# A change to a kernel

A Trainium2 kernel in raw Bass. Each change is traced through the code before it is run; then its result is given, and at the end why.

## The inputs

From the reference program:

~~~python
kernel_name = 'mk_perceiver_d4_seqx_r4_8d9d63'
~~~

The reference program's inputs, by name, type and shape:

~~~text
x: float32 [16, 64, 256]
ctx_1024: float32 [16, 1601, 256]
mask_Bx1x1xS2_fk0: float32 [16, 1, 1, 1601]
mask_BxS2_ik0: int32 [16, 1601]
L0_xattn_Wq: float32 [256, 256]
L0_xattn_bq: float32 [256]
L0_xattn_Wk: float32 [256, 256]
L0_xattn_bk: float32 [256]
L0_xattn_Wv: float32 [256, 256]
L0_xattn_bv: float32 [256]
L0_xattn_Wo: float32 [256, 256]
L0_xattn_bo: float32 [256]
L0_attn_qkv_w: float32 [768, 256]
L0_attn_proj_w: float32 [256, 256]
L0_attn_proj_b: float32 [256]
L0_attn_slopes: float32 [16]
L0_ffn_gate_w: float32 [64, 256]
L0_ffn_gate_bias: float32 [64]
L0_ffn_Wg: float32 [64, 176, 256]
L0_ffn_Wu: float32 [64, 176, 256]
L0_ffn_Wd: float32 [64, 256, 176]
L0_ffn_Sg: float32 [352, 256]
L0_ffn_Su: float32 [352, 256]
L0_ffn_Sd: float32 [256, 352]
L1_xattn_Wq: float32 [256, 256]
L1_xattn_bq: float32 [256]
L1_xattn_Wk: float32 [256, 256]
L1_xattn_bk: float32 [256]
L1_xattn_Wv: float32 [256, 256]
L1_xattn_bv: float32 [256]
L1_xattn_Wo: float32 [256, 256]
L1_xattn_bo: float32 [256]
L1_attn_Wq: float32 [256, 1024]
L1_attn_Wk: float32 [256, 1024]
L1_attn_Wv: float32 [256, 1024]
L1_attn_Wo: float32 [1024, 256]
L1_ffn_fast_b: float32 [16, 16]
L1_ffn_w_fc: float32 [1024, 256]
L1_ffn_w_proj: float32 [256, 1024]
L1_ffn_u: float32 [1024, 16]
L1_ffn_v: float32 [16, 256]
L1_ffn_gate: float32 []
L2_xattn_Wq: float32 [256, 256]
L2_xattn_bq: float32 [256]
L2_xattn_Wk: float32 [256, 256]
L2_xattn_bk: float32 [256]
L2_xattn_Wv: float32 [256, 256]
L2_xattn_bv: float32 [256]
L2_xattn_Wh: float32 [256, 256]
L2_xattn_bh: float32 [256]
L2_attn_lower_bound: float32 [256]
L2_attn_W_in: float32 [256, 768]
L2_attn_b_in: float32 [768]
L2_attn_W_out: float32 [256, 256]
L2_attn_b_out: float32 [256]
L2_attn_gamma: float32 [256]
L2_attn_beta: float32 [256]
L2_ffn_router_w: float32 [256, 14]
L2_ffn_w1: float32 [14, 256, 512]
L2_ffn_b1: float32 [14, 512]
L2_ffn_w2: float32 [14, 512, 256]
L2_ffn_b2: float32 [14, 256]
L3_xattn_Wq: float32 [256, 256]
L3_xattn_bq: float32 [256]
L3_xattn_Wk: float32 [256, 256]
L3_xattn_bk: float32 [256]
L3_xattn_Wv: float32 [256, 256]
L3_xattn_bv: float32 [256]
L3_xattn_Wo: float32 [256, 256]
L3_xattn_bo: float32 [256]
L3_attn_Wq: float32 [256, 256]
L3_attn_bq: float32 [256]
L3_attn_Wk: float32 [256, 256]
L3_attn_bk: float32 [256]
L3_attn_Wv: float32 [256, 256]
L3_attn_bv: float32 [256]
L3_ffn_W1: float32 [1024, 256]
L3_ffn_b1: float32 [1024]
L3_ffn_W2: float32 [256, 1024]
L3_ffn_b2: float32 [256]
L3_ffn_scale: float32 []
~~~

## The kernel

This version passes the check below. Parts that the changes do not touch are left out, as marked.

~~~python
from collections import namedtuple
from contextlib import ExitStack, contextmanager
import numpy as np
import concourse.bass as bass
from concourse import mybir
F32 = mybir.dt.float32
I32 = mybir.dt.int32
F32R = mybir.dt.float32r
ALU = mybir.AluOpType
ACT = mybir.ActivationFunctionType
AX = mybir.AxisListType
P = 128
B, S, D = 16, 64, 256
TOK = B * S
TILES = TOK // P
# ... lines 16 to 25 left out
def stage(nc, names):
    sems = [nc.alloc_semaphore(f"{n}_{nc.next_id()}") for n in names.split()]
# ... lines 28 to 32 left out
def spread(ap, shape):
    return ap.to_broadcast(list(shape))
class Net:
    def __init__(self, nc, dram, ctx):
        self.nc, self.dram = nc, dram
        self.ctx = ctx
        self.x = self.sb("x_tok", [P, TILES, D])
        self.xnT = self.sb("xnT", [P, KC, TOK])
        self.actT = self.sb("actT", [P, KC, TOK])
# ... lines 42 to 48 left out
        self.qT = self.sb("qT", [P, KC, TOK])
# ... lines 50 to 53 left out
        whole = [ctx.enter_context(nc.psum_tensor(f"banks{i}", [P, 2048], F32)) for i in range(2)]
# ... lines 55 to 57 left out
    def eight_chunks(self, name):
        narrow = self.actT
        with self.nc.sbuf_tensor(name, [P, 8, TOK], F32) as self.actT:
            yield
        self.actT = narrow
    def sb(self, name, shape, dt=F32, ctx=None):
        return (ctx or self.ctx).enter_context(self.nc.sbuf_tensor(name, shape, dt))
# ... lines 65 to 142 left out
def refresh(net, tag, add=None, query=None, xn=None):
    nc, d = net.nc, net.dram
    names = ("made biased added stats_ready var_ready std_ready rstd_ready xn_ready turned taken wq_in mask_in q_full "
             "bias_scaled q_ready m_full m_high m_low stored")
    with ExitStack() as mem, stage(nc, names) as (
            block, made, biased, added, stats_ready, var_ready, std_ready, rstd_ready, xn_ready, turned, taken, wq_in,
            mask_in, q_full, bias_scaled, q_ready, m_full, m_high, m_low, stored):
# ... lines 150 to 170 left out
        if query:
            @block.sync
            def _(sp):
# ... lines 174 to 178 left out
                if mask:
                    sp.wait_ge(m_high, 1)
                    sp.wait_ge(m_low, 1)
                    sp.dma_start(query.m_rows, m_parts[:].bitcast(F32)).then_inc(stored, 16)
                    sp.wait_ge(stored, 16)
# ... lines 184 to 222 left out
        def _(dve):
            for t in range(TILES + 1):
# ... lines 225 to 243 left out
                if mask and t == MASK_AT:
# ... lines 245 to 247 left out
                    else:
                        nc.vector.tensor_scalar(m[:], m[:].bitcast(I32), 0.0, -3e38, ALU.is_equal, ALU.mult).then_inc(m_full, 1)
# ... lines 250 to 284 left out
def cross_attention(net, tag, wk, bk, wv, bv, qT, m_rows, ahead):
# ... lines 286 to 299 left out
    with ExitStack() as mem, stage(nc, names) as (
# ... lines 301 to 364 left out
        def _(sp):
            def load_context(b, k):
                sp.dma_start(staged(b, k), d["ctxT"][bass.ds(b, 1), k].rearrange("o p n -> p (o n)")).then_inc(raw_in[k], 16)
            def load_masks(b, u):
                rows = m_rows[bass.ds(b, 1)].rearrange("o r n -> r (o n)")
# ... lines 370 to 408 left out
        def _(pe):
# ... lines 410 to 426 left out
            def scores(b, u, c, g):
# ... lines 428 to 432 left out
                shift = nm[:, c].unsqueeze(1)
# ... lines 434 to 551 left out
        def _(dve):
# ... lines 553 to 579 left out
            def take_v(b, u, n, bank):
                lo, hi = VALUE_TILES[n]
                dve.wait_ge(v_full, VALUES * b + n + 1)
                for t in range(lo, hi):
                    w = P if t < KEY_TILES - 1 else LAST_KEYS
                    heads = v[0:w, u, t].rearrange("p (h x f) -> p h x f", x=3, f=16)[:, :, 0:3:2]
                    ins = nc.vector.tensor_tensor(
                        heads, bank[0:w, (t - lo) * D:(t - lo + 1) * D].rearrange("p (h e f) -> p h e f", e=2, f=16),
                        bvb[0:w].rearrange("p (h e f) -> p h e f", e=2, f=16), ALU.add)
                ins.then_inc(v_taken, 1)
            def divide(b, bank):
# ... lines 591 to 594 left out
                nc.vector.tensor_tensor(net.actT[:, 0:KC, bass.ds(b * S, S)], num[:], rec[:], ALU.mult).then_inc(out_ready, 1)
            def take_q(b, u):
                for e in range(2):
                    nc.vector.tensor_scalar(qb[:, u, :, e * S:(e + 1) * S], qT[:, :, bass.ds(b * S, S)],
# ... lines 599 to 673 left out
def self_attention(net, tag, width, chunks, wts, extra_bias, ahead):
    with ExitStack() as mem:
        F = chunks * P
        qT = net.sb(tag + "_qT", [P, chunks, TOK], ctx=mem)
        kT = net.sb(tag + "_kT", [P, chunks, TOK], ctx=mem)
# ... lines 679 to 725 left out
def rotary_moved(net, tag, chunks, wts, outs):
# ... lines 727 to 732 left out
    with ExitStack() as mem, stage(nc, names) as (
# ... lines 734 to 736 left out
        raw = net.sb(tag + "_raw", [P, RING, TOK], ctx=mem)
        swap = net.sb(tag + "_swap", [P, RING, TOK], ctx=mem)
        part = net.sb(tag + "_part", [P, RING, 2, TOK], ctx=mem)
        def by_batch(a):
            return a.rearrange("p (b s) -> p b s", s=S)
        def table(r):
# ... lines 743 to 778 left out
        def _(dve):
            dve.wait_ge(tab_in, 16)
            for n in range(len(UNITS) + 1):
                if n < len(UNITS):
# ... lines 783 to 785 left out
                    nc.vector.tensor_tensor(by_batch(part[:, n % RING, 0]), by_batch(raw[:, n % RING]), table(0),
                                            ALU.mult).then_inc(multiplied, 1)
                if n:
                    m = n - 1
                    dve.wait_ge(swapped[m % RING], 16 * BLOCKS * (m // RING + 1))
                    nc.vector.tensor_tensor(by_batch(part[:, m % RING, 1]), by_batch(swap[:, m % RING]), table(1),
# ... lines 792 to 798 left out
def attend_pairs(net, tag, width, chunks, wv, extra_bias, qT, kT, ahead):
# ... lines 800 to 805 left out
    with ExitStack() as mem, stage(nc, names) as (
# ... lines 807 to 819 left out
        if extra_bias == "alibi":
            slopes = net.sb(tag + "_slopes", [P, HEADS], ctx=mem)
            bias = net.sb(tag + "_bias", [P, HEADS, S], ctx=mem)
            qm = net.sb(tag + "_qm", [P, 2, chunks, TOK], ctx=mem)
# ... lines 824 to 826 left out
        def place(h):
# ... lines 828 to 830 left out
        def per_head(a):
            return spread(a.unsqueeze(2), (P, HEADS, S))
# ... lines 833 to 841 left out
        def _(pe):
            def scores(n):
# ... lines 844 to 847 left out
                for h in range(HEADS):
                    j, at = place(h)
# ... lines 850 to 910 left out
        def _(dve):
            def shift_scores(n):
# ... lines 913 to 920 left out
                else:
                    nc.vector.scalar_tensor_tensor(sc[:, u], net.ps[0].rearrange("p (h s) -> p h s", s=S), 0.125,
                                                   spread(dist[:].unsqueeze(1), (P, HEADS, S)), ALU.mult,
# ... lines 924 to 933 left out
            def divide(n):
# ... lines 935 to 938 left out
                scale = rs[:, n % 2].rearrange("p (i o) -> p o i", o=2).unsqueeze(3)
# ... lines 940 to 942 left out
            if extra_bias == "alibi":
                nc.vector.tensor_tensor(bias[:], spread(dist[:].unsqueeze(1), (P, HEADS, S)), per_head(slopes[:]),
# ... lines 945 to 978 left out
def causal_attention(net, tag):
# ... lines 980 to 982 left out
    with ExitStack() as mem, stage(nc, names) as (
# ... lines 984 to 990 left out
        qk = net.sb(tag + "_qk", [P, 2, KC, TOK], ctx=mem)
# ... lines 992 to 1125 left out
def rank_below(nc, dve, link, gt, eq, vals, tri, rank, n):
    shape = (P, TILES * n * n)
    for t in range(TILES):
        a = spread(vals[:, t, :].unsqueeze(1), (P, n, n))
        b = spread(vals[:, t, :].unsqueeze(2), (P, n, n))
        nc.vector.tensor_tensor(gt[:, t], a, b, ALU.is_gt)
        link(nc.vector.tensor_tensor(eq[:, t], a, b, ALU.is_equal))
# ... lines 1133 to 1137 left out
def route_groups(net, tag, score, left):
    nc, d = net.nc, net.dram
    E, G, K = 64, 8, 8
    with ExitStack() as mem, stage(nc, "w_in logits sig chain rw_ready") as (
# ... lines 1142 to 1151 left out
        best = net.sb(tag + "_best", [P, TILES, K], ctx=mem)
        tot = net.sb(tag + "_tot", [P, TILES], ctx=mem)
        @block.sync
        def _(sp):
            sp.dma_start(w[:], d["gate_wT"].rearrange("(c p) n -> p c n", p=P)).then_inc(w_in, 16)
            sp.dma_start(gb[:], spread(d["gate_bias"], (P, E))).then_inc(w_in, 16)
            sp.dma_start(tri[:], spread(d["tri8"].unsqueeze(0), (P, G, G))).then_inc(w_in, 16)
# ... lines 1159 to 1171 left out
        def _(dve):
            done = [0]
            def link(ins):
                done[0] += 1
                ins.then_inc(chain, 1)
                dve.wait_ge(chain, done[0])
            dve.wait_ge(w_in, 48)
            dve.wait_ge(sig, 1)
            link(nc.vector.tensor_tensor(choice[:], score[:], spread(gb[:].unsqueeze(1), (P, TILES, E)), ALU.add))
            for t in range(TILES):
                for g in range(G):
                    ins = nc.vector.max(top[:, t, g], choice[:, t, g * 8:(g + 1) * 8])
            link(ins)
# ... lines 1185 to 1187 left out
            link(nc.vector.tensor_tensor(choice[:].rearrange("p t (g e) -> p (t g) e", g=G),
                                         choice[:].rearrange("p t (g e) -> p (t g) e", g=G),
                                         spread(gs[:].rearrange("p t g -> p (t g)").unsqueeze(2), (P, TILES * G, 8)),
                                         ALU.mult))
            for t in range(TILES):
                ins = nc.vector.max(best[:, t], choice[:, t])
            link(ins)
            for t in range(TILES):
                ins = nc.vector.match_replace(left[:, t], best[:, t], choice[:, t], -3e38)
            link(ins)
            link(nc.vector.tensor_scalar(left[:], left[:], -3e38, None, ALU.is_equal))
            link(nc.vector.tensor_tensor(score[:], score[:], left[:], ALU.mult))
            link(nc.vector.tensor_reduce(tot[:], score[:], AX.X, ALU.add))
            link(nc.vector.tensor_scalar(tot[:], tot[:], 1e-20, None, ALU.add))
            link(nc.vector.reciprocal(tot[:], tot[:]))
            link(nc.vector.tensor_tensor(score[:], score[:], spread(tot[:].unsqueeze(2), (P, TILES, E)), ALU.mult))
            nc.vector.tensor_scalar(score[:], score[:], 2.5, None, ALU.mult).then_inc(rw_ready, 1)
            dve.wait_ge(rw_ready, 1)
def routed_experts(net, tag, xn, score, mask, x_rows, y_rows):
    nc, d = net.nc, net.dram
    E, K = 64, 8
    GU, HID = 352, 88
    WIDTH = KC * GU + 2 * D
    SLOTS = 7
    X_RING, Y_RING, BACK = 8, 8, 4
    PAIRED = TILES * K
    SHARED = 2 * TILES
    UNITS = SHARED + ROUTED_TILES
    names = ("const_in shared_in rows_out counted totals_ready chain owner_ready owner_turned tiles_known ones_made ones_used index_known "
             "gu_full silu_done h_ready turned xT_ready h_turned hT_ready down_done shared_added y_ready weighted added "
             + " ".join(f"w_in{s}" for s in range(SLOTS)) + " " + " ".join(f"x_in{s}" for s in range(X_RING)) + " "
             + " ".join(f"stored{s}" for s in range(Y_RING)) + " " + " ".join(f"back{r}" for r in range(BACK)))
    with ExitStack() as mem, stage(nc, names) as (
            block, const_in, shared_in, rows_out, counted, totals_ready, chain, owner_ready, owner_turned, tiles_known, ones_made,
            ones_used, index_known, gu_full, silu_done, h_ready, turned, xT_ready, h_turned, hT_ready, down_done, shared_added, y_ready,
            weighted, added, *sems):
        w_in, sems = sems[:SLOTS], sems[SLOTS:]
        x_in, sems = sems[:X_RING], sems[X_RING:]
        stored, back = sems[:Y_RING], sems[Y_RING:]
        before = net.sb(tag + "_before", [P, P], ctx=mem)
        const = net.sb(tag + "_const", [P, 9], ctx=mem)
        pre = net.sb(tag + "_pre", [P, TILES + 1, E], ctx=mem)
        steps = net.sb(tag + "_steps", [P, E, 8], ctx=mem)
        need = net.sb(tag + "_need", [P, E], ctx=mem)
        sums = net.sb(tag + "_sums", [P, 2, 2 * E], ctx=mem)
        base = net.sb(tag + "_base", [P, E], ctx=mem)
        begun = net.sb(tag + "_begun", [P, E], ctx=mem)
        owner = net.sb(tag + "_owner", [P, 1], ctx=mem)
        owner_i = net.sb(tag + "_owneri", [1, P], I32, ctx=mem)
        spot = net.sb(tag + "_spot", [P, TILES, E], ctx=mem)
# ... lines 1238 to 1247 stand in the diff
        ws = net.sb(tag + "_ws", [P, 2, WIDTH], ctx=mem)
        w = net.sb(tag + "_w", [P, SLOTS, WIDTH], ctx=mem)
        xt = net.sb(tag + "_xt", [P, X_RING, D], ctx=mem)
        xT = net.sb(tag + "_xT", [P, 2, KC, P], ctx=mem)
        g = net.sb(tag + "_g", [P, 2, 2 * HID], ctx=mem)
        h = net.sb(tag + "_h", [P, 2, 2 * HID], ctx=mem)
        hT = net.sb(tag + "_hT", [HID, 2, 2, P], ctx=mem)
        y = net.sb(tag + "_y", [P, Y_RING, D], ctx=mem)
        yt = net.sb(tag + "_yt", [P, BACK, K, D], ctx=mem)
        edges, iota = const[:, 0:8], const[:, 8:9]
        x_ps, gu_ps = [net.bank(0), net.bank(1)], [net.bank(2), net.bank(3)]
        h_ps, y_ps = [net.bank(4), net.bank(5)], [net.bank(6), net.bank(7)]
        cum, count = net.bank(0), net.bank(1)
        table = net.bank(0)[:, 0:P]
        def weights(n):
            return ws[:, n % 2] if n < SHARED else w[:, (n - SHARED) % SLOTS]
        def output(n):
            return n // 2 if n < SHARED else TILES + n - SHARED
        def uses(ring, s):
            return (ROUTED_TILES - s + ring - 1) // ring
        @block.sync
        def _(sp):
            def load_weights(j):
                e = sp.value_load(owner_i[0:1, j:j + 1], min_val=0, max_val=E - 1)
                sp.dma_start(w[:, j % SLOTS], d["L0_pack"][bass.ds(e, 1)].rearrange("o p n -> p (o n)")).then_inc(w_in[j % SLOTS], 16)
            sp.dma_start(before[:], d["before"]).then_inc(const_in, 16)
            sp.dma_start(const[:], d["sort_rows"]).then_inc(const_in, 16)
            sp.dma_start(pair[:], d["pair_rows"]).then_inc(const_in, 16)
            sp.dma_start(ws[:], d["L0_shared"].rearrange("s p n -> p s n")).then_inc(shared_in, 16)
            sp.dma_start(x_rows.rearrange("(t p) n -> p t n", p=P), xn[:]).then_inc(rows_out, 16)
            sp.wait_ge(tiles_known, 1)
            for j in range(SLOTS):
                load_weights(j)
            for j in range(SLOTS, ROUTED_TILES):
                sp.wait_ge(down_done, SHARED + j - SLOTS + 1)
                load_weights(j)
            for s in range(Y_RING):
                sp.wait_ge(stored[s], 16 * uses(Y_RING, s))
            for t in range(TILES):
                if t >= BACK:
                    sp.wait_ge(added, K * (t - BACK + 2 - t % 2))
                rows = y_rows[t * P * K:(t + 1) * P * K, :].rearrange("(p k) n -> p (k n)", p=P)
                sp.dma_start(yt[:, t % BACK].rearrange("p k n -> p (k n)"), rows).then_inc(back[t % BACK], 16)
        @block.gpsimd
        def _(pool):
            def gather(j):
# ... lines 1294 to 1305 stand in the diff
            for j in range(X_RING):
                gather(j)
            for j in range(ROUTED_TILES):
                if j + X_RING < ROUTED_TILES:
                    gather(j + X_RING)
                scatter(j)
        @block.tensor
        def _(pe):
            def turn(n):
                j = n - SHARED
                pe.wait_ge(x_in[j % X_RING], 16 * (j // X_RING + 1))
                if j >= 2:
                    pe.wait_ge(xT_ready, j - 1)
                for c in range(KC):
                    last = nc.tensor.transpose(x_ps[j % 2][:, c * P:(c + 1) * P], xt[:, j % X_RING, c * P:(c + 1) * P], net.ident[:])
                last.then_inc(turned, 1)
            def gate_up(n):
                j = n - SHARED
                if j >= 0:
                    pe.wait_ge(w_in[j % SLOTS], 16 * (j // SLOTS + 1))
                    pe.wait_ge(xT_ready, j + 1)
                if n >= 2:
                    pe.wait_ge(h_ready, n - 1)
                for k in range(KC):
                    x = net.xnT[:, k, (n // 2) * P:(n // 2 + 1) * P] if j < 0 else xT[:, j % 2, k]
                    last = nc.tensor.matmul(gu_ps[n % 2][:, 0:GU], x, weights(n)[:, k * GU:(k + 1) * GU], start=(k == 0),
                                            stop=(k == KC - 1))
                last.then_inc(gu_full, 1)
            def turn_hidden(n):
                pe.wait_ge(h_ready, n + 1)
                if n >= 2:
                    pe.wait_ge(hT_ready, n - 1)
                for i in range(2):
                    last = nc.tensor.transpose(h_ps[n % 2][0:HID, i * P:(i + 1) * P], h[:, n % 2, i * HID:(i + 1) * HID], net.ident[:])
                last.then_inc(h_turned, 1)
# ... lines 1341 to 1354 left out
            def index(t):
                pe.wait_ge(ones_made, 2 * t + 2)
                for k in range(K):
                    last = nc.tensor.matmul(table, of_row[:, t % 2, k], of_tile[:, t % 2, k], start=(t == k == 0),
                                            stop=(t == TILES - 1 and k == K - 1))
# ... lines 1360 to 1379 left out
        def _(dve):
            done = [0]
            def link(ins):
                done[0] += 1
                ins.then_inc(chain, 1)
                dve.wait_ge(chain, done[0])
            nc.vector.memset(pre[:, 0], 0.0).then_inc(totals_ready, 1)
            nc.vector.memset(sums[:], 0.0).then_inc(totals_ready, 1)
            dve.wait_ge(totals_ready, 2)
            dve.wait_ge(counted, 1)
            for t in range(TILES):
                link(nc.vector.tensor_tensor(pre[:, t + 1], pre[:, t], count[:, t * E:(t + 1) * E], ALU.add))
            dve.wait_ge(const_in, 48)
            link(nc.vector.tensor_tensor(steps[:], spread(pre[:, TILES].unsqueeze(2), (P, E, 8)),
                                         spread(edges.unsqueeze(1), (P, E, 8)), ALU.is_gt))
            link(nc.vector.tensor_reduce(need[:], steps[:], AX.X, ALU.add))
            link(nc.vector.tensor_copy(sums[:, 0, E:], need[:]))
            for s in range(6):
                a, b = sums[:, s % 2], sums[:, 1 - s % 2]
                link(nc.vector.tensor_tensor(b[:, E:], a[:, E:], a[:, E - (1 << s):2 * E - (1 << s)], ALU.add))
            link(nc.vector.tensor_tensor(base[:], sums[:, 0, E:], need[:], ALU.subtract))
            link(nc.vector.tensor_scalar(begun[:], base[:], iota, None, ALU.is_le))
            nc.vector.tensor_reduce(owner[:], begun[:], AX.X, ALU.add).then_inc(owner_ready, 1)
            link(nc.vector.tensor_tensor(spot[:], cum.rearrange("p (t e) -> p t e", e=E), pre[:, 0:TILES], ALU.add))
            link(nc.vector.tensor_scalar(base[:], base[:], float(P), 1.0, ALU.mult, ALU.add))
            link(nc.vector.tensor_tensor(spot[:], spot[:], spread(base[:].unsqueeze(1), (P, TILES, E)), ALU.add))
            link(nc.vector.tensor_tensor(spot[:], spot[:], mask[:], ALU.mult))
            for t in range(TILES):
                ins = nc.vector.max(slot[:, t], spot[:, t])
            link(ins)
            link(nc.vector.tensor_scalar(slot_i[:, 0], slot[:].rearrange("p t k -> p (t k)"), -1.0, None, ALU.add))
            nc.vector.tensor_scalar(slot_i[:, 1], slot_i[:, 0], 7, None, ALU.logical_shift_right).then_inc(chain, 1)
            link_two = nc.vector.tensor_scalar(slot_i[:, 2], slot_i[:, 0], P - 1, None, ALU.bitwise_and)
            done[0] += 1
            link(link_two)
            link(nc.vector.tensor_copy(place[:], slot_i[:, 1:3]))
            dve.wait_ge(owner_turned, 1)
            nc.vector.tensor_scalar(owner_i[:], count[0:1, 0:P], -1.0, None, ALU.add).then_inc(tiles_known, 1)
            def ones(t):
                if t >= 2:
# ... lines 1420 to 1435 stand in the diff
                if j >= 2:
                    dve.wait_ge(gu_full, n - 1)
                nc.vector.tensor_copy(xT[:, j % 2], x_ps[j % 2][:, 0:D].rearrange("p (c n) -> p c n", c=KC)).then_inc(xT_ready, 1)
            def multiply(n):
                dve.wait_ge(silu_done, n + 1)
                if n >= 2:
                    dve.wait_ge(h_turned, n - 1)
                nc.vector.tensor_tensor(h[:, n % 2], g[:, n % 2], gu_ps[n % 2][:, 2 * HID:GU], ALU.mult).then_inc(h_ready, 1)
            def take_output(n):
                o = output(n)
                dve.wait_ge(down_done, n + 1)
                if n < SHARED:
                    nc.vector.tensor_tensor(net.x[:, o], net.x[:, o], y_ps[o % 2][:, 0:D], ALU.add).then_inc(shared_added, 1)
                    return
                j = n - SHARED
                if j >= Y_RING:
                    dve.wait_ge(stored[j % Y_RING], 16 * (j // Y_RING))
                nc.vector.tensor_copy(y[:, j % Y_RING], y_ps[o % 2][:, 0:D]).then_inc(y_ready, 1)
            def find_weights(t):
                u = t % 2
                link(nc.vector.tensor_tensor(eq[:, u], spread(spot[:, t].unsqueeze(1), (P, K, E)),
                                             spread(slot[:, t].unsqueeze(2), (P, K, E)), ALU.is_equal))
                link(nc.vector.tensor_tensor(eq[:, u], eq[:, u], spread(score[:, t].unsqueeze(1), (P, K, E)), ALU.mult))
                nc.vector.tensor_reduce(weight[:, t], eq[:, u], AX.X, ALU.add).then_inc(weighted, 1)
            for n in range(-3, UNITS):
                if SHARED <= n + 3 < UNITS:
                    take_rows(n + 3)
                if 0 <= n + 2 < TILES:
                    ones(n + 2)
                if n + 2 == TILES:
                    index()
                if 0 <= n + 2 < UNITS:
                    multiply(n + 2)
                if n >= 0 and (n >= SHARED or n % 2):
                    take_output(n)
# ... lines 1471 to 1474 left out
            for n in range(TILES * K):
                t, k = 2 * (n // (2 * K)) + n % 2, n // 2 % K
# ... lines 1477 to 1482 left out
            dve.wait_ge(added, TILES * K)
# ... lines 1484 to 1500 left out
def top1_experts(net, tag, xn, x_rows, y_rows):
    nc, d = net.nc, net.dram
    E, FC = 14, 4
    o_2, o_b1, o_b2 = KC * FC * P, KC * FC * P + FC * D, KC * FC * P + FC * D + FC
    SLOTS = 6
    PART = 7
    names = ("router_in const_in zero_set cleared logits chain shifted ex weighted counted cum_full tiles_known slots_known "
             "scattered turned xT_ready h_full h_ready y_full y_ready stored added "
             + " ".join(f"w_in{s}" for s in range(SLOTS)) + " " + " ".join(f"x_in{n}" for n in range(TOP1_TILES // PART)) + " "
             + " ".join(f"back{t}" for t in range(TILES)))
    with ExitStack() as mem, stage(nc, names) as (
            block, router_in, const_in, zero_set, cleared, logits, chain, shifted, ex, weighted, counted, cum_full,
            tiles_known, slots_known, scattered, turned, xT_ready, h_full, h_ready, y_full, y_ready, stored, added, *sems):
        w_in, x_in, back = sems[:SLOTS], sems[SLOTS:-TILES], sems[-TILES:]
        rt = net.sb(tag + "_gw", [P, KC, E], ctx=mem)
        before = net.sb(tag + "_before", [P, P], ctx=mem)
        tri = net.sb(tag + "_tri", [P, E, E], ctx=mem)
        const = net.sb(tag + "_const", [P, E + 8 + TOP1_TILES], ctx=mem)
# ... lines 1519 to 1540 left out
        xt = net.sb(tag + "_xt", [P, TOP1_TILES, D], ctx=mem)
# ... lines 1542 to 1545 left out
        desc, edges, iota = const[:, 0:E], const[:, E:E + 8], const[:, E + 8:]
# ... lines 1547 to 1550 left out
        def _(sp):
            sp.dma_start(rt[:], d["router_w"].rearrange("(c p) n -> p c n", p=P)).then_inc(router_in, 16)
            sp.dma_start(const[:], spread(d["sort_const"], (P, E + 8 + TOP1_TILES))).then_inc(const_in, 16)
            sp.dma_start(tri[:], spread(d["tri14"].unsqueeze(0), (P, E, E))).then_inc(const_in, 16)
            sp.dma_start(before[:], d["before"]).then_inc(const_in, 16)
            sp.wait_ge(zero_set, 1)
            sp.dma_start(x_rows.rearrange("(j p) n -> p j n", p=P), spread(zero[:].unsqueeze(1), (P, TOP1_TILES, D))).then_inc(
                cleared, 16)
            sp.wait_ge(tiles_known, 1)
            for j in range(TOP1_TILES + SLOTS):
                if j >= SLOTS:
                    n = j - SLOTS
                    sp.wait_ge(y_ready, n + 1)
                    sp.dma_start(y_rows[n * P:(n + 1) * P, :], y[:, n]).then_inc(stored, 16)
                if j < TOP1_TILES:
                    s = j % SLOTS
                    e = sp.value_load(owner_i[0:1, j:j + 1], min_val=0, max_val=E - 1)
                    sp.dma_start(w[:, s], d["L2_pack"][bass.ds(e, 1)].rearrange("o p n -> p (o n)")).then_inc(w_in[s], 16)
            sp.wait_ge(stored, 16 * TOP1_TILES)
        @block.gpsimd
        def _(pool):
# ... lines 1572 to 1574 left out
            for t in range(TILES):
                pool.indirect_dma_start(x_rows, bass.IndirectOffsetOnAxis(ap=slot_i[:, t:t + 1], axis=0), xn[:, t, :],
                                        None).then_inc(scattered, 16)
            pool.wait_ge(stored, 16 * TOP1_TILES)
            for t in range(TILES):
                pool.indirect_dma_start(yt[:, t, :], None, y_rows,
                                        bass.IndirectOffsetOnAxis(ap=slot_i[:, t:t + 1], axis=0)).then_inc(back[t], 16)
        @block.tensor
        def _(pe):
            def turn(j):
                pe.wait_ge(x_in[j // PART], 16)
                if j >= 2:
                    pe.wait_ge(xT_ready, j - 1)
                for c in range(KC):
                    last = nc.tensor.transpose(x_ps[j % 2][:, c * P:(c + 1) * P], xt[:, j, c * P:(c + 1) * P], net.ident[:])
# ... lines 1590 to 1629 left out
        def _(dve):
            done = [0]
            def link(ins):
                done[0] += 1
                ins.then_inc(chain, 1)
                dve.wait_ge(chain, done[0])
            def each_token(a):
                return spread(a.unsqueeze(2), (P, TILES, E))
# ... lines 1638 to 1641 left out
            link(nc.vector.tensor_tensor(eq[:], lg, each_token(top[:]), ALU.is_equal))
            dve.wait_ge(const_in, 48)
            link(nc.vector.tensor_tensor(eq[:], eq[:], spread(desc.unsqueeze(1), (P, TILES, E)), ALU.mult))
            link(nc.vector.tensor_reduce(first[:], eq[:], AX.X, ALU.max))
            link(nc.vector.tensor_tensor(mask[:], eq[:], each_token(first[:]), ALU.is_equal))
# ... lines 1647 to 1650 left out
            link(nc.vector.tensor_tensor(steps[:], spread(count.unsqueeze(2), (P, E, 8)), spread(edges.unsqueeze(1), (P, E, 8)),
                                         ALU.is_gt))
            link(nc.vector.tensor_reduce(need[:], steps[:], AX.X, ALU.add))
            link(nc.vector.tensor_tensor(below[:], tri[:], spread(need[:].unsqueeze(1), (P, E, E)), ALU.mult))
            link(nc.vector.tensor_reduce(base[:], below[:], AX.X, ALU.add))
            link(nc.vector.tensor_tensor(begun[:], spread(base[0:1].unsqueeze(1), (1, TOP1_TILES, E)),
                                         spread(iota[0:1].unsqueeze(2), (1, TOP1_TILES, E)), ALU.is_le))
# ... lines 1658 to 1660 left out
            link(nc.vector.tensor_tensor(spot[:], pre[:], spread(off[:].unsqueeze(1), (P, TILES, E)), ALU.add))
# ... lines 1662 to 1685 left out
        def _(act):
# ... lines 1687 to 1689 left out
            for n in range(TOP1_TILES // PART):
                rows = x_rows[n * PART * P:(n + 1) * PART * P, :].rearrange("(j p) n -> p j n", p=P)
                act.dma_start(xt[:, n * PART:(n + 1) * PART], rows).then_inc(x_in[n], 16)
            for j in range(TOP1_TILES):
# ... lines 1694 to 1696 left out
                for c in range(FC):
                    ins = nc.scalar.activation(h[:, j % 2, c], h_ps[j % 2][:, c * P:(c + 1) * P], ACT.Gelu,
                                               bias=w[:, j % SLOTS, o_b1 + c:o_b1 + c + 1])
                ins.then_inc(h_ready, 1)
# ... lines 1701 to 1705 left out
def ternary_hidden(net, tag, wprT):
    nc, d = net.nc, net.dram
    R = 16
    MAGIC = 12582912.0
# ... lines 1710 to 1712 left out
    with ExitStack() as mem, stage(nc, names) as (
# ... lines 1714 to 1743 left out
        def _(dve):
            done = [0]
            def link(ins):
                done[0] += 1
                ins.then_inc(chain, 1)
                dve.wait_ge(chain, done[0])
            def rounded(n, h):
# ... lines 1751 to 1756 left out
                for t in range(s.start, s.stop):
                    ins = nc.vector.tensor_scalar(q[n][:, t], w[n][:, t], rs[n][:, t:t + 1], MAGIC, ALU.mult, ALU.add)
                link(ins)
# ... lines 1760 to 1844 left out
def scan_mixer(net, tag, y):
# ... lines 1846 to 1849 left out
    with ExitStack() as mem, stage(nc, names) as (
# ... lines 1851 to 1856 left out
        lam = net.sb(tag + "_lam", [P, 2, TOK], ctx=mem)
        oml = net.sb(tag + "_oml", [P, 2, TOK], ctx=mem)
        u = net.sb(tag + "_u", [P, 2, 2, TOK], ctx=mem)
        fwd = net.sb(tag + "_f", [P, 2, 2, TOK], ctx=mem)
        rev = net.sb(tag + "_r", [P, 2, 2, TOK], ctx=mem)
# ... lines 1862 to 1866 left out
        def lam_at(n):
            return spread(lam[:, :, n * S:n * S + S].unsqueeze(2), (P, 2, 2, S))
        def half_at(buf, a, n):
            return buf[:, a, :, n * S:n * S + S]
        def half_lam_at(a, n):
            return spread(lam[:, a, n * S:n * S + S].unsqueeze(1), (P, 2, S))
# ... lines 1873 to 1960 left out
def lora_ffn(net, tag, out):
    nc, d = net.nc, net.dram
    names = ("w1_in w2_in table_in bias_in cleared ev_picked c_picked e2_picked g_picked ev_made e1_ready c_made c_taken "
             "e2_made e2_ready made taken g_made g_taken p_made biased added stored")
    with ExitStack() as mem, stage(nc, names) as (
            block, w1_in, w2_in, table_in, bias_in, cleared, ev_picked, c_picked, e2_picked, g_picked, ev_made, e1_ready,
            c_made, c_taken, e2_made, e2_ready, made, taken, g_made, g_taken, p_made, biased, added, stored):
# ... lines 1968 to 1990 left out
        def _(sp):
# ... lines 1992 to 1999 left out
            for t in range(TILES):
                sp.wait_ge(added, t + 1)
                sp.dma_start(out[t * P:(t + 1) * P, :], net.x[:, t, :]).then_inc(stored, 16)
            sp.wait_ge(stored, 16 * TILES)
# ... lines 2004 to 2011 left out
        def _(dve):
            for h in range(2):
                for c in range(KC):
                    src = token_rows(c, 1, h).unsqueeze(1)
                    nc.vector.tensor_copy(pick_e1[:, h, c].rearrange("p (x b i) -> p x b i", x=4, i=4),
                                          spread(src, (P, 4, 8, 4))).then_inc(ev_picked, 1)
            for h in range(2):
                for c in range(KC):
                    src = token_rows(c, 2, h).unsqueeze(1)
# ... lines 2021 to 2139 left out
def heads_reshaped(net, tag, scratch):
    nc, d = net.nc, net.dram
    names = "turned taken stored loaded turned_back taken_back"
    with ExitStack() as mem, stage(nc, names) as (block, turned, taken, stored, loaded, turned_back, taken_back):
        a = net.sb(tag + "_a", [P, TILES, D], ctx=mem)
        r = net.sb(tag + "_r", [P, TILES, D], ctx=mem)
        @block.sync
        def _(sp):
            for t in range(TILES):
                sp.wait_ge(taken, t + 1)
                for e in range(2):
                    sp.dma_start(scratch[2 * t + e].rearrange("h s f -> s h f"),
                                 a[e * S:(e + 1) * S, t, :].rearrange("p (h f) -> p h f", f=16)).then_inc(stored, 16)
            sp.wait_ge(stored, 32 * TILES)
            flat = scratch.rearrange("b h s f -> (b h s f)").rearrange("(t p n) -> p t n", p=P, n=D)
            sp.dma_start(r[:], flat).then_inc(loaded, 16)
        @block.tensor
        def _(pe):
            for t in range(TILES):
                for c in range(KC):
                    last = nc.tensor.transpose(net.bank(t)[:, c * P:(c + 1) * P], net.actT[:, c, t * P:(t + 1) * P],
                                               net.ident[:])
                last.then_inc(turned, 1)
            pe.wait_ge(loaded, 16)
            pe.wait_ge(taken, TILES)
            for t in range(TILES):
                for c in range(KC):
                    last = nc.tensor.transpose(net.bank(t)[:, c * P:(c + 1) * P], r[:, t, c * P:(c + 1) * P], net.ident[:])
                last.then_inc(turned_back, 1)
        @block.scalar
        def _(act):
            for t in range(TILES):
                act.wait_ge(turned, t + 1)
                nc.scalar.activation(a[:, t, :], net.bank(t)[:, 0:D], ACT.Copy).then_inc(taken, 1)
            for t in range(TILES):
                act.wait_ge(turned_back, t + 1)
                nc.scalar.activation(net.actT[:, 0:KC, t * P:(t + 1) * P],
                                     net.bank(t)[:, 0:D].rearrange("p (c n) -> p c n", c=KC), ACT.Copy).then_inc(taken_back, 1)
def program(nc, dram, out, only=None):
    with ExitStack() as ctx:
# ... lines 2180 to 2186 stand in the diff
        def query(layer, mask=None):
            pre = f"L{layer}_xattn_"
            return Query(pre + "Wq", pre + "bq", pre + "Wk", mask, m_rows)
        def xattn(layer, wo, bo, masked):
            pre = f"L{layer}_xattn_"
            cross_attention(net, f"x{layer}", pre + "Wk", pre + "bk", pre + "Wv", pre + "bv", net.qT,
                            m_rows if masked else None, (pre + wo, pre + bo))
            return Add(pre + wo, pre + bo)
        refresh(net, "nx0", query=query(0))
        out_of_cross = xattn(0, "Wo", "bo", False)
        refresh(net, "na0", add=out_of_cross)
        self_attention(net, "a0", 16, 2, ["L0_q", "L0_qr", "L0_k", "L0_kr", "L0_v"], "alibi", ("L0_proj", "L0_proj_b"))
        with ExitStack() as mem:
            xn = net.sb("nf0_xn", [P, TILES, D], ctx=mem)
            refresh(net, "nf0", add=Add("L0_proj", "L0_proj_b"), xn=xn)
            score, mask = (net.sb(n, [P, TILES, 64], ctx=mem) for n in ("r0_score", "r0_mask"))
            route_groups(net, "r0", score, mask)
            routed_experts(net, "e0", xn, score, mask, routed_x, routed_y)
        refresh(net, "nx1", query=query(1, "mask_f32"))
        out_of_cross = xattn(1, "Wo", "bo", True)
        refresh(net, "na1", add=out_of_cross)
        with net.eight_chunks("act_a1"), ExitStack() as mem:
            wo = net.sb("pa1_w", [P, 8, D], ctx=mem)
            self_attention(net, "a1", 64, 8, ["L1_q", "L1_k", "L1_v"], "band", ("L1_attn_Wo", None, wo))
            refresh(net, "nf1", add=Add("L1_attn_Wo", None, 8, None, wo))
        with net.eight_chunks("act_f1"), ExitStack() as mem:
            wprT = net.sb("wprT", [P, 8, D], ctx=mem)
            ternary_hidden(net, "th", wprT)
            refresh(net, "nx2", add=Add(None, None, 8, None, wprT, False), query=query(2))
        out_of_cross = xattn(2, "Wh", "bh", False)
        heads_reshaped(net, "xr2", scratch)
        refresh(net, "na2", add=out_of_cross)
        with net.eight_chunks("act_mix"), ExitStack() as mem:
            y = net.sb("mix_y", [P, TILES, D], ctx=mem)
            scan_mixer(net, "sm", y)
            norm(net, "ny2", y, "L2_attn_gamma", "L2_attn_beta", ("L2_attn_W_out", "L2_attn_b_out"))
        with ExitStack() as mem:
            xn = net.sb("nf2_xn", [P, TILES, D], ctx=mem)
            refresh(net, "nf2", add=Add("L2_attn_W_out", "L2_attn_b_out", KC, net.xnT), xn=xn)
            top1_experts(net, "e2", xn, x_rows, y_rows)
# ... lines 2227 to 2235 left out
ROUTED_TILES = (TOK * 8 + 64 * (P - 1)) // P
TOP1_TILES = (TOK + 14 * (P - 1)) // P
def _columns(v, chunks):
    return np.ascontiguousarray(v.reshape(chunks, P).T)
def _rope(head_dim, sections):
    inv = (1.0 / 10000.0 ** (np.arange(0, head_dim, 2, dtype=np.float32) / np.float32(head_dim))).astype(np.float32)
    ang = np.arange(S, dtype=np.float32)[:, None] * inv[None, :]
    j = np.arange(P) % head_dim
    f = ang.T[j % (head_dim // 2)]
    sign = np.where(j < head_dim // 2, -1.0, 1.0).astype(np.float32)[:, None]
    return np.stack([np.cos(f), np.sin(f) * sign], 1).astype(np.float32)
def _rotated(w, head_dim):
    shape = w.shape
    w = w.reshape(shape[0], -1, 2, head_dim // 2)
    return np.ascontiguousarray(w[:, :, ::-1, :].reshape(shape))
def arrange(a):
    f = np.float32
    o = {"x": np.ascontiguousarray(a["x"].reshape(TOK, D))}
    T = lambda m: np.ascontiguousarray(m.T)
    row = lambda v: np.ascontiguousarray(v.reshape(1, -1))
    o["ctxT"] = np.ascontiguousarray(a["ctx_1024"].transpose(0, 2, 1).reshape(B, KC, P, CTX))
    o["mask_f32"] = np.ascontiguousarray(a["mask_Bx1x1xS2_fk0"].reshape(B, CTX))
    o["mask_int"] = np.ascontiguousarray(a["mask_BxS2_ik0"])
    o["ident"] = np.eye(P, dtype=f)
    o["stack2"] = np.concatenate([np.eye(S, dtype=f)] * 2)
    p = np.arange(P)
    o["swap16"] = np.eye(P, dtype=f)[p ^ 16]
    o["parity"] = np.stack([(p // 16 % 2 == 0) * 0.25, (p // 16 % 2 == 1) * 0.25, (p < 64) * 0.125, (p >= 64) * 0.125]
                           + [(p // 16 == m) * 0.25 for m in range(8)]
                           + [p // 16 % 2 == 0, p // 16 % 2 == 1], 1).astype(f)
# ... lines 2266 to 2271 left out
        o[pre + "bv"], o[pre + bo] = row(a[pre + "bv"]), row(a[pre + bo])
    qkv = T(a["L0_attn_qkv_w"])
    o["L0_q"], o["L0_k"], o["L0_v"] = (np.ascontiguousarray(qkv[:, n * D:(n + 1) * D]) for n in range(3))
    blocks = {"L0": [[8 * (i % 2) + 2 * (i // 2) + half for i in range(8)] for half in range(2)],
              "L1": [[4 * (i % 4) + 2 * half + i // 4 for i in range(8)] for half in range(2)]}
    def value_columns(m, layer):
        m = m.reshape(D, HEADS, -1)
        return np.ascontiguousarray(np.stack([m[:, b].reshape(D, -1) for b in blocks[layer]]))
    def output_rows(m, layer):
        return np.ascontiguousarray(m.reshape(HEADS, -1, D)[sum(blocks[layer], [])].reshape(-1, D))
    o["L0_v"] = value_columns(o["L0_v"], "L0")
    o["L0_qr"], o["L0_kr"] = _rotated(o["L0_q"], 16), _rotated(o["L0_k"], 16)
    o["L0_proj"], o["L0_proj_b"] = output_rows(T(a["L0_attn_proj_w"]), "L0"), row(a["L0_attn_proj_b"])
    heads = np.arange(16).reshape(2, 4, 2).transpose(1, 0, 2).reshape(-1)
    o["slopes"] = row(a["L0_attn_slopes"][heads])
    pos = np.arange(S, dtype=f)
    diff = pos[None, :] - pos[:, None]
    o["L1_v"] = value_columns(np.ascontiguousarray(a["L1_attn_Wv"]), "L1")
    o["a0_dist"] = np.concatenate([np.minimum(diff, 0.0) * 8.0] * 2).astype(f)
    o["a0_rope"] = _rope(16, 2)
    for n, w in (("q", "Wq"), ("k", "Wk")):
        o["L1_" + n] = np.ascontiguousarray(a["L1_attn_" + w])
    o["L1_attn_Wo"] = output_rows(a["L1_attn_Wo"], "L1")
    o["a1_dist"] = np.concatenate([np.where(np.abs(diff) <= S // 4, 0.0, NEG)] * 2).astype(f)
    o["a1_rope"] = _rope(64, 2)
    o["gate_wT"], o["gate_bias"] = T(a["L0_ffn_gate_w"]), row(a["L0_ffn_gate_bias"])
    o["tri8"] = np.tril(np.ones((8, 8), f), -1)
    o["tri14"] = np.tril(np.ones((14, 14), f), -1)
    def by_expert(gate, up, down):
        n = gate.shape[0]
        both = np.concatenate([gate.transpose(0, 2, 1), up.transpose(0, 2, 1)], 2).reshape(n, KC, P, 352)
        both = both.transpose(0, 2, 1, 3).reshape(n, P, -1)
        rows = down.transpose(0, 2, 1).reshape(n, 2, 88, D).transpose(0, 2, 1, 3).reshape(n, 88, -1)
        return np.concatenate([both, np.pad(rows, ((0, 0), (0, P - 88), (0, 0)))], 2).astype(f)
    o["L0_pack"] = by_expert(a["L0_ffn_Wg"], a["L0_ffn_Wu"], a["L0_ffn_Wd"])
# ... lines 2307 to 2313 stand in the diff
    b1 = a["L2_ffn_b1"].reshape(14, 4, P).transpose(0, 2, 1)
    b2 = np.repeat(a["L2_ffn_b2"].reshape(14, 1, D), P, 1)
    o["L2_pack"] = np.ascontiguousarray(np.concatenate([w1, w2, b1, b2], 2).astype(f))
    o["sort_const"] = np.concatenate([14 - np.arange(14), P * np.arange(8), np.arange(TOP1_TILES)]).astype(f).reshape(1, -1)
    o["before"] = np.triu(np.ones((P, P), f), 1)
    o["router_w"] = np.ascontiguousarray(a["L2_ffn_router_w"])
    o["L1_ffn_w_fc"], o["L1_ffn_w_proj"] = (np.ascontiguousarray(a["L1_ffn_" + n]) for n in ("w_fc", "w_proj"))
    o["L1_ffn_v"], o["L1_ffn_fbT"], o["L1_ffn_uT"] = np.ascontiguousarray(a["L1_ffn_v"]), T(a["L1_ffn_fast_b"]), T(a["L1_ffn_u"])
    o["L1_ffn_gate"] = a["L1_ffn_gate"].reshape(1, 1)
    split = lambda m: m.reshape(*m.shape[:-1], -1, P, 2)
    o["L2_attn_W_in"] = np.ascontiguousarray(np.moveaxis(split(a["L2_attn_W_in"]), -1, -2).reshape(D, 6 * P))
    o["L2_attn_b_in"] = np.ascontiguousarray(np.moveaxis(split(a["L2_attn_b_in"]), -1, -2).reshape(6, P).T)
    for n, k in (("lower_bound", "lb"), ("gamma", "gamma"), ("beta", "beta")):
        o["L2_attn_" + k] = np.ascontiguousarray(a["L2_attn_" + n].reshape(P, 2))
    o["L2_attn_W_out"] = np.ascontiguousarray(a["L2_attn_W_out"].reshape(P, 2, D).transpose(1, 0, 2).reshape(D, D))
    o["L2_attn_b_out"] = row(a["L2_attn_b_out"])
    for w in ("Wq", "Wk", "Wv"):
        o["L3_attn_" + w] = T(a["L3_attn_" + w])
    o["L3_attn_bq"], o["L3_attn_bk"] = _columns(a["L3_attn_bq"], KC), _columns(a["L3_attn_bk"], KC)
    o["L3_attn_bv"] = row(a["L3_attn_bv"])
    blk, q = p // S, p % S
    o["causal"] = np.where((blk[:, None] == blk[None, :]) & (q[None, :] <= q[:, None]), 0.0, NEG).astype(f)
    o["L3_ffn_W1T"], o["L3_ffn_W2T"] = T(a["L3_ffn_W1"]), T(a["L3_ffn_W2"])
    o["L3_ffn_b1"], o["L3_ffn_b2"] = _columns(a["L3_ffn_b1"], 8), row(a["L3_ffn_b2"])
    o["L3_ffn_scale"] = a["L3_ffn_scale"].reshape(1, 1)
    o["own_rows"] = (p[:, None] % 32 // 4 == np.arange(HALF)[None, :] // S).astype(f)
    o["own_tile"] = (p[:, None] % 8 // 4 == p[None, :] // S).astype(f)
    o["m4"] = (p[:, None] % 4 == np.arange(4)[None, :]).astype(f)
    return o
def kernel(**inputs):
    import concourse.bacc as bacc
    from concourse.bass_utils import run_bass_kernel_spmd as run
    nc = bacc.Bacc("TRN2", target_bir_lowering=False, num_devices=1)
    arrays, dram = {}, {}
    for name, v in arrange({k: np.asarray(v) for k, v in inputs.items()}).items():
        arrays["in_" + name] = v
        dram[name] = nc.dram_tensor("in_" + name, v.shape, mybir.dt.from_np(v.dtype), kind="ExternalInput").ap()
    out = nc.dram_tensor("out_x", (TOK, D), F32, kind="ExternalOutput").ap()
    program(nc, dram, out)
    r = run(nc, [arrays], core_ids=[0])
    return r.results[0]["out_x"].reshape(B, S, D)
~~~

## The check

Each version is built for the chip and then run in the instruction-level simulator with its race detector on. The run must end, and the outputs must be finite and agree with the reference within bounds. A version can fail by a data race, a semaphore race, a deadlock, NaN or inf, wrong values, a read of memory that it has not written, or a refusal by the build. The simulator fills memory that was never written with NaN and refuses most reads of bytes that still belong to an earlier tile. The race detector takes semaphore waits and drains, with what follows from them, as order. Queue order serves between TensorE's matmuls and transposes, except in the row-tile case below; on another engine it does not order a compute instruction's write after an earlier compute instruction's read, whatever the distance. It also counts as data races, when nothing orders them, two engines on one PSUM bank and 32-partition quadrant, reads included; two matmuls from different row tiles of one tiling mode into one bank and quadrant; and two Pool instructions in which different Q7 cores both read or both write the same 16 partitions, the cores being counted from each operand's start partition. A wait on an engine's compute instruction covers its earlier compute instructions. Most reads of SBUF or PSUM bytes last written under another tensor's name are refused, padding included.

## Change 1, to the kernel above

~~~diff
--- before.py
+++ after.py
@@ -1238,10 +1238,11 @@
         slot = net.sb(tag + "_slot", [P, TILES, K], ctx=mem)
         slot_i = net.sb(tag + "_sloti", [P, 3, PAIRED], I32, ctx=mem)
         place = net.sb(tag + "_place", [P, 2, PAIRED], ctx=mem)
-        pair = net.sb(tag + "_pair", [P, PAIRED + P], ctx=mem)
+        pair = net.sb(tag + "_pair", [P, PAIRED + 2 * P], ctx=mem)
         of_tile = net.sb(tag + "_oftile", [P, 2, K, P], ctx=mem)
         of_row = net.sb(tag + "_ofrow", [P, 2, K, P], ctx=mem)
         to_pair = net.sb(tag + "_topair", [P, P], I32, ctx=mem)
+        spare = net.sb(tag + "_spare", [P, P], ctx=mem)
         to_token = net.sb(tag + "_totoken", [P, P], I32, ctx=mem)
         eq = net.sb(tag + "_eq", [P, 2, K, E], ctx=mem)
         weight = net.sb(tag + "_weight", [P, TILES, K], ctx=mem)
@@ -1294,12 +1295,12 @@
                 s = j % X_RING
                 if j >= X_RING:
                     pool.wait_ge(turned, j - X_RING + 1)
-                pool.indirect_dma_start(xt[:, s], None, x_rows, bass.IndirectOffsetOnAxis(ap=to_token[:, j:j + 1], axis=0), bounds_check=TOK - 1, oob_is_err=False).then_inc(x_in[s], 16)
+                pool.indirect_dma_start(xt[:, s], None, x_rows, bass.IndirectOffsetOnAxis(ap=to_token[:, j:j + 1], axis=0)).then_inc(x_in[s], 16)
             def scatter(j):
                 s = j % Y_RING
                 pool.wait_ge(y_ready, j + 1)
                 pool.indirect_dma_start(y_rows, bass.IndirectOffsetOnAxis(ap=to_pair[:, j:j + 1], axis=0), y[:, s],
-                                        None, bounds_check=TOK * K - 1, oob_is_err=False).then_inc(stored[s], 16)
+                                        None).then_inc(stored[s], 16)
             nc.gpsimd.memset(xt[:], 0.0).then_inc(rows_out, 1)
             pool.wait_ge(rows_out, 17)
             pool.wait_ge(index_known, 1)
@@ -1420,16 +1421,16 @@
                     dve.wait_ge(ones_used, t - 1)
                 for k in range(K):
                     n = t * K + k
-                    ins = nc.vector.tensor_scalar(of_tile[:, t % 2, k], pair[:, PAIRED:], place[:, 0, n:n + 1], pair[:, n:n + 1],
+                    ins = nc.vector.tensor_scalar(of_tile[:, t % 2, k], pair[:, PAIRED:PAIRED + P], place[:, 0, n:n + 1], pair[:, n:n + 1],
                                                   ALU.is_equal, ALU.mult)
                 ins.then_inc(ones_made, 1)
-                nc.vector.tensor_tensor(of_row[:, t % 2], spread(pair[:, PAIRED:].unsqueeze(1), (P, K, P)),
+                nc.vector.tensor_tensor(of_row[:, t % 2], spread(pair[:, PAIRED:PAIRED + P].unsqueeze(1), (P, K, P)),
                                         spread(place[:, 1, t * K:(t + 1) * K].unsqueeze(2), (P, K, P)), ALU.is_equal).then_inc(ones_made, 1)
             def index():
                 dve.wait_ge(ones_used, TILES)
-                link(nc.vector.tensor_scalar(to_pair[:], table, -1.0, None, ALU.add))
-                link(nc.vector.tensor_scalar(to_pair[:], to_pair[:], 2 * TOK * K - 1, None, ALU.bitwise_and))
-                nc.vector.tensor_scalar(to_token[:], to_pair[:], 3, None, ALU.logical_shift_right).then_inc(index_known, 1)
+                link(nc.vector.scalar_tensor_tensor(spare[:], table, 0.0, pair[:, PAIRED + P:], ALU.is_equal, ALU.mult))
+                link(nc.vector.scalar_tensor_tensor(to_pair[:], table, -1.0, spare[:], ALU.add, ALU.add))
+                nc.vector.tensor_scalar(to_token[:], to_pair[:], 3, TOK - 1, ALU.logical_shift_right, ALU.bitwise_and).then_inc(index_known, 1)
             def take_rows(n):
                 j = n - SHARED
                 dve.wait_ge(turned, j + 1)
@@ -2180,7 +2181,7 @@
         net = Net(nc, dram, ctx)
         scratch = nc.dram_tensor("heads_scratch", (B, HEADS, S, 16), F32, kind="Internal").ap()
         routed_x = nc.dram_tensor("routed_x", (TOK, D), F32, kind="Internal").ap()
-        routed_y = nc.dram_tensor("routed_y", (TOK * 8, D), F32, kind="Internal").ap()
+        routed_y = nc.dram_tensor("routed_y", (TOK * 8 + P * P, D), F32, kind="Internal").ap()
         x_rows, y_rows = (nc.dram_tensor(n, (TOP1_TILES * P, D), F32, kind="Internal").ap() for n in ("x_rows", "y_rows"))
         m_rows = nc.dram_tensor("mask_rows", (B, 2, CTX), F32, kind="Internal").ap()
         load_all(net)
@@ -2307,7 +2308,8 @@
     o["L0_shared"] = by_expert(a["L0_ffn_Sg"].reshape(2, 176, D), a["L0_ffn_Su"].reshape(2, 176, D),
                                a["L0_ffn_Sd"].reshape(D, 2, 176).transpose(1, 0, 2))
     pairs = 8 * np.arange(TOK).reshape(TILES, P, 1) + np.arange(1, 9)
-    o["pair_rows"] = np.concatenate([pairs.transpose(1, 0, 2).reshape(P, -1), np.tile(np.arange(P), (P, 1))], 1).astype(f)
+    o["pair_rows"] = np.concatenate([pairs.transpose(1, 0, 2).reshape(P, -1), np.tile(np.arange(P), (P, 1)),
+                                      8 * TOK + 1 + p[:, None] + P * np.arange(P)], 1).astype(f)
     o["sort_rows"] = np.concatenate([np.tile(P * np.arange(8), (P, 1)), p[:, None]], 1).astype(f)
     w1 = a["L2_ffn_w1"].reshape(14, KC, P, 512).transpose(0, 2, 1, 3).reshape(14, P, -1)
     w2 = a["L2_ffn_w2"].reshape(14, 4, P, D).transpose(0, 2, 1, 3).reshape(14, P, -1)
~~~

### Trace

1. The diff, hunk by hunk.
   - `pair` widens from PAIRED + P to PAIRED + 2P columns, and a new SBUF tensor `spare` [P, P] F32 appears.
   - The gather loses `bounds_check=TOK - 1, oob_is_err=False`, and the scatter loses its own pair of arguments.
   - `ones` now slices `pair[:, PAIRED:PAIRED + P]` twice.
   - `index()` replaces add and mask by two `scalar_tensor_tensor` instructions, and the last `tensor_scalar` gains `TOK - 1` and `bitwise_and`.
   - `routed_y` grows by P * P rows.
   - `pair_rows` gains P host columns.

2. Sizes. TOK = 16 * 64 = 1024, TILES = 8, K = 8, so PAIRED = 64 and `pair` is [128, 320]. The host concatenates on axis 1: `pairs.transpose(1, 0, 2).reshape(P, -1)` is (128, 64), the tile part is (128, 128), and `8 * TOK + 1 + p[:, None] + P * np.arange(P)` broadcasts to (128, 128). The total is (128, 320), which equals the destination of `sp.dma_start(pair[:], d["pair_rows"])`. `p` is `np.arange(P)` and is still used as a column in the next line, `p[:, None]`. Every byte of `pair` is written under its own name, and `const_in` still counts three transfers to 48.

3. Does any slice of `pair` take the wrong width now? `of_tile[:, t % 2, k]` is [P, 128] and `pair[:, PAIRED:PAIRED + P]` is columns 64 to 191, 128 wide. `of_row` is [P, 8, 128] and its spread source is the same 128 columns. `pair[:, n:n + 1]` runs n = 0 to 63. The new block is columns 192 to 319, 128 wide, matching `spare`. Widths agree.

4. What is in `table` when `index()` reads it? It is bank 0, columns 0 to 127. The matmul uses `start=(t == k == 0)`, so only the first of 64 matmuls clears bits, and each writes all 128 partitions and 128 columns. Each adds a one-hot product: row by `place[:, 1]`, column by `place[:, 0]`, value `pair[:, n]` = 8 * token + 1 + k, from 1 to 8192. An empty slot gets a sum of zeros, exactly 0. So `is_equal` 0.0 separates empty from filled, as filled is at least 1.

5. `index()` by hand.
   - A filled slot with value 8192: the first instruction gives (0) * pair = 0 in `spare`; the second gives 8192 - 1 + 0 = 8191; the third gives 8191 >> 3 = 1023, and 1023 & 1023 = 1023.
   - A filled slot with value 1 gives 0 and token 0.
   - An empty slot at p = 0, c = 0: `spare` = 8193, `to_pair` = 8192, 8192 >> 3 = 1024, & 1023 = 0.
   - An empty slot in the middle, p = 5, c = 60: `spare` = 8193 + 5 + 7680 = 15878, `to_pair` = 15877, >> 3 = 1984, & 1023 = 960.
   - The last, p = 127, c = 127: `spare` = 24576, `to_pair` = 24575, >> 3 = 3071, & 1023 = 1023.
   All numbers stay far below 2^24, the limit that the Trainium skill's VectorE page gives for exact integers in fp32 arithmetic.

6. Can an index leave its tensor now that no bounds check skips it? `routed_x` has 1024 rows and tokens lie in 0 to 1023. `routed_y` has 8192 + 16384 = 24576 rows and the largest `to_pair` is 24575. ROUTED_TILES = (8192 + 8128) // 128 = 127, so columns 0 to 126 are used and the largest scattered index is 24447. In range. The form without bounds arguments is one that `top1_experts` prints for both directions.

7. Do scatters collide? Up to eight are in flight, one per `y` slot. Spare rows 8192 + p + 128c are distinct for every (p, c), and filled rows are distinct pairs below 8192. The DMA warning about repeated destination indices is therefore met. Repeated source rows in the gather are only reads.

8. Are spare rows ever read? `rows = y_rows[t * P * K:(t + 1) * P * K, :]` ends at 8 * 1024 = 8192 for t = 7. They are written and not read. The load still follows `sp.wait_ge(stored[s], 16 * uses(Y_RING, s))` for all eight rings.

9. Operand legality. First instruction: in0 `table` in PSUM, in1 `pair` in SBUF, out SBUF: one PSUM tensor, and all start at partition 0. The second has `spare` in place of `pair` and an int32 output. The same builder with a PSUM in0 and a spread SBUF in1 is in `shift_scores`. The third has int32 in and out with two raw-bit ops, shift then AND; each op appears alone with an integer immediate on `slot_i`, and a pair of immediates with two ops is in `refresh`. Bit-vector mode covers both ops, so no arithmetic op is mixed in.

10. Order on VectorE. `dve.wait_ge(ones_used, TILES)` precedes the table reads. That the increments of `ones_used` ride on the matmuls is in left-out lines, but the same wait guarded the removed read. `link` around the first new instruction makes `spare` complete before the second reads it; `link` around the second does so for `to_pair` before the third. The chain count rises by two as before, so no later link value shifts.

11. Order against other engines. Pool waits `index_known` 1, raised by the third instruction, which itself follows both linked ones; `to_pair` and `to_token` are both complete by then. Bank 0 is next written by `turn` on `x_ps[0]`, which needs `x_in[0]`, hence a gather, hence `index_known`. The second table read is finished by the chain wait, so no bank conflict opens.

12. The gather now fills rows that used to remain zero from `nc.gpsimd.memset(xt[:], 0.0)`. The memset still precedes through `rows_out` 17, and that count also covers the DMA that writes `x_rows`. Later gathers wait `turned` at j - 7, so slot 0 for j = 8 waits `turned` 1. The spare rows hold real token rows, so expert outputs on them are finite, and they land only in rows that nobody loads.

13. Space. SBUF grows by 512 B for `pair` and 512 B for `spare`; the total cannot be formed with the `Net` lines left out, but the printed tensors of this block come to about 130 KiB, with about 44 KiB more live around them, well under 208 KiB. DRAM grows by 16 MiB against 24 GiB.

14. Weighing. No fault was found. The riskiest new access is the unguarded scatter into the spare rows; it is closed by `(TOK * 8 + P * P, D)` together with the distinct host values minus one. A residual doubt is the builder's treatment of two integer immediates in one raw-bit instruction. The forecast is a pass.

Verdict before the run: it passes the check (chance of passing: 90 in 100).

### Result

The version passed the check. It also gave the right result on a Trainium2 chip.

## Why change 1 passed

A near version failed with a data race:

~~~text
RaceCondition: Single-core race (core 0)
WRITE(routed_y) without proper synchronization with prior op WRITE(routed_y) that updates stored2_13659 to 16, but this WRITE only waited on stored2_13659 >= 0. Both are SDMA packets (numbered per (queue, engine) ring, over the whole run, in the order their producers registered them): prior is packet #13 on SWDGE queue 0 (qPoolDynamic) engine 2; current is packet #19 on SWDGE queue 0 (qPoolDynamic) engine 2: same ring (engine 2), but no packet from #13 up to (not including) #19 carries DMB or WB, and a bit on the later packet itself orders nothing before it. Remedy: DMB or WB on the earlier pa [cut]
[cut]
~~~

From that version to this one (the hunks that bear on the fault; 2 others are left out):

~~~diff
--- before.py
+++ after.py
@@ -1422,12 +1422,12 @@
                 for k in range(K):
                     n = t * K + k
-                    ins = nc.vector.tensor_scalar(of_tile[:, t % 2, k], pair[:, PAIRED:], place[:, 0, n:n + 1], pair[:, n:n + 1],
+                    ins = nc.vector.tensor_scalar(of_tile[:, t % 2, k], pair[:, PAIRED:PAIRED + P], place[:, 0, n:n + 1], pair[:, n:n + 1],
                                                   ALU.is_equal, ALU.mult)
                 ins.then_inc(ones_made, 1)
-                nc.vector.tensor_tensor(of_row[:, t % 2], spread(pair[:, PAIRED:].unsqueeze(1), (P, K, P)),
+                nc.vector.tensor_tensor(of_row[:, t % 2], spread(pair[:, PAIRED:PAIRED + P].unsqueeze(1), (P, K, P)),
                                         spread(place[:, 1, t * K:(t + 1) * K].unsqueeze(2), (P, K, P)), ALU.is_equal).then_inc(ones_made, 1)
             def index():
                 dve.wait_ge(ones_used, TILES)
-                link(nc.vector.tensor_scalar(spare[:], table, 0.0, const[:, 9:10], ALU.is_equal, ALU.mult))
+                link(nc.vector.scalar_tensor_tensor(spare[:], table, 0.0, pair[:, PAIRED + P:], ALU.is_equal, ALU.mult))
                 link(nc.vector.scalar_tensor_tensor(to_pair[:], table, -1.0, spare[:], ALU.add, ALU.add))
                 nc.vector.tensor_scalar(to_token[:], to_pair[:], 3, TOK - 1, ALU.logical_shift_right, ALU.bitwise_and).then_inc(index_known, 1)
@@ -2182,5 +2182,5 @@
         scratch = nc.dram_tensor("heads_scratch", (B, HEADS, S, 16), F32, kind="Internal").ap()
         routed_x = nc.dram_tensor("routed_x", (TOK, D), F32, kind="Internal").ap()
-        routed_y = nc.dram_tensor("routed_y", (TOK * 8 + P, D), F32, kind="Internal").ap()
+        routed_y = nc.dram_tensor("routed_y", (TOK * 8 + P * P, D), F32, kind="Internal").ap()
         x_rows, y_rows = (nc.dram_tensor(n, (TOP1_TILES * P, D), F32, kind="Internal").ap() for n in ("x_rows", "y_rows"))
         m_rows = nc.dram_tensor("mask_rows", (B, 2, CTX), F32, kind="Internal").ap()
@@ -2309,6 +2309,7 @@
                                a["L0_ffn_Sd"].reshape(D, 2, 176).transpose(1, 0, 2))
     pairs = 8 * np.arange(TOK).reshape(TILES, P, 1) + np.arange(1, 9)
-    o["pair_rows"] = np.concatenate([pairs.transpose(1, 0, 2).reshape(P, -1), np.tile(np.arange(P), (P, 1))], 1).astype(f)
-    o["sort_rows"] = np.concatenate([np.tile(P * np.arange(8), (P, 1)), p[:, None], p[:, None] + TOK * 8 + 1], 1).astype(f)
+    o["pair_rows"] = np.concatenate([pairs.transpose(1, 0, 2).reshape(P, -1), np.tile(np.arange(P), (P, 1)),
+                                      8 * TOK + 1 + p[:, None] + P * np.arange(P)], 1).astype(f)
+    o["sort_rows"] = np.concatenate([np.tile(P * np.arange(8), (P, 1)), p[:, None]], 1).astype(f)
     w1 = a["L2_ffn_w1"].reshape(14, KC, P, 512).transpose(0, 2, 1, 3).reshape(14, P, -1)
     w2 = a["L2_ffn_w2"].reshape(14, 4, P, D).transpose(0, 2, 1, 3).reshape(14, P, -1)
~~~

The change drops the scatter's bounds arguments, so an empty slot, whose row was formerly skipped, now writes to `routed_y`. It could break most easily if two empty slots shared a row. `scatter(j)` waits only on `y_ready`. `take_output` waits on `stored` only to reuse the same `y` slot, so up to eight consecutive scatters, each in its own slot, are unordered among themselves.

What keeps it right is `8 * TOK + 1 + p[:, None] + P * np.arange(P)`. An empty slot at partition p, column c gets row 8192 + p + 128c, distinct for all 16384 pairs, and `(TOK * 8 + P * P, D)` makes room for it. Filled slots stay in 0 to 8191.

The near version takes `const[:, 9:10]`, filled with `p[:, None] + TOK * 8 + 1`. That value ignores c, so every empty slot of partition p goes to row 8192 + p, and only P spare rows exist. Its message shows two SDMA writes of `routed_y`. The prior one updates `stored2` to 16, so it is the scatter of j = 2. The later scatter is not named; it is likely one whose slot on the same partition is also empty.

The deciding rule is in the DMA skill page: of two DMAs on one engine, the later one's write is not ordered after the earlier one's write. The message applies it to packets on one ring.

The trace in hindsight. The forecast was right. Step 7 decided it: scatters overlap, and "Spare rows 8192 + p + 128c are distinct for every (p, c)"; step 6 bounds them, the largest scattered index being 24447 of 24576 rows. Recounted, one sentence is too broad: step 12 says that the skipped rows used to remain zero, which holds only until an earlier gather has filled that row of the `xt` slot; from j = 8 on a skipped row could hold an older token row. The verdict does not rest on it. Step 10 rested on left-out lines for the increments of `ones_used`, and step 13 on an SBUF total that could not be formed. The pass settles both for the check, along with the doubt in step 14 about two integer immediates in one raw-bit `tensor_scalar`; the right result on the chip supports the latter there too.

To carry over. When an indirect scatter stops skipping out-of-range rows and sends them to spare rows, check that each spare index is unique across all scatters in flight, not merely within one DMA, and that the destination has a row for each.
